# Reworked tail of the attention pipeline: a dedicated schedule for the last two heads, new PSUM bank assignments for the last head, and finer-grained final adds and stores

A Trainium2 kernel in raw Bass, reviewed for correctness before it was run.

## The reference

~~~python
import numpy as np
import jax
import jax.numpy as jnp
def _softmax(x, axis=-1):
    return jax.nn.softmax(x, axis=axis)
def _gelu(x):
    return jax.nn.gelu(x, approximate=True)
def _silu(x):
    return jax.nn.silu(x)
def _sigmoid(x):
    return jax.nn.sigmoid(x)
def _layernorm(x, axis=-1, eps=1e-05):
    m = jnp.mean(x, axis=axis, keepdims=True)
    v = jnp.var(x, axis=axis, keepdims=True)
    return (x - m) / jnp.sqrt(v + eps)
def _scatter_add(tgt, idx, src, axis=0):
    return tgt.at[idx].add(src)
def _segment_sum(src, seg, n):
    return jax.ops.segment_sum(src, seg, n)
kernel_name = 'mk_prb_d1_jaxref_r8_114a4e'
def setup_inputs(seed: int=0):
    np.random.seed(seed)
    _w = jnp.asarray
    def _L0_attn_setup():
        import jax, jax.numpy as jnp
        import numpy as np
        N_HEADS = 16
        HEAD_DIM = 128
        ROPE_BASE = 10000.0
        def _apply_rope(x, start_pos):
            B, T, H, Dh = x.shape
            half = Dh // 2
            inv_freq = 1.0 / ROPE_BASE ** (jnp.arange(0, Dh, 2, dtype=jnp.float32) / Dh)
            pos = jnp.arange(T, dtype=jnp.float32) + start_pos
            ang = pos[:, None] * inv_freq[None, :]
            cos = jnp.cos(ang)[None, :, None, :].astype(x.dtype)
            sin = jnp.sin(ang)[None, :, None, :].astype(x.dtype)
            x1 = x[..., 0::2]
            x2 = x[..., 1::2]
            r1 = x1 * cos - x2 * sin
            r2 = x1 * sin + x2 * cos
            return jnp.stack([r1, r2], axis=-1).reshape(B, T, H, Dh)
        key = jax.random.key(seed)
        k0, k1, k2, k3, k4 = jax.random.split(key, 5)
        B, T, D = (2, 256, 256)
        d_lat = 128
        x = jax.random.normal(k0, (B, T, D), dtype=jnp.float32)
        wq = jax.random.normal(k1, (D, N_HEADS * HEAD_DIM), dtype=jnp.float32) / np.sqrt(D)
        w_down = jax.random.normal(k2, (D, d_lat), dtype=jnp.float32) / np.sqrt(D)
        w_up = jax.random.normal(k3, (d_lat, 2 * N_HEADS * HEAD_DIM), dtype=jnp.float32) / np.sqrt(d_lat)
        wo = jax.random.normal(k4, (N_HEADS * HEAD_DIM, D), dtype=jnp.float32) / np.sqrt(N_HEADS * HEAD_DIM)
        return {'x': x, 'wq': wq, 'w_down': w_down, 'w_up': w_up, 'wo': wo}
    _L0_attn_in = _L0_attn_setup()
    def _L0_ffn_setup():
        import jax, jax.numpy as jnp
        import numpy as np
        B, S, D = (2, 256, 256)
        E, H, TOP_K = (8, 176, 2)
        SH = 176
        ROUTED_SCALE = 2.5
        key = jax.random.key(seed)
        ks = jax.random.split(key, 8)
        std = 0.02
        return {'x': jax.random.normal(ks[0], (B, S, D), jnp.float32), 'gate_w': jax.random.normal(ks[1], (E, D), jnp.float32) * std, 'w1': jax.random.normal(ks[2], (E, D, H), jnp.float32) * std, 'w3': jax.random.normal(ks[3], (E, D, H), jnp.float32) * std, 'w2': jax.random.normal(ks[4], (E, H, D), jnp.float32) * std, 'sw1': jax.random.normal(ks[5], (D, SH), jnp.float32) * std, 'sw3': jax.random.normal(ks[6], (D, SH), jnp.float32) * std, 'sw2': jax.random.normal(ks[7], (SH, D), jnp.float32) * std}
    _L0_ffn_in = _L0_ffn_setup()
    _d = {'L0_attn_x': _L0_attn_in['x'], 'L0_attn_wq': _L0_attn_in['wq'], 'L0_attn_w_down': _L0_attn_in['w_down'], 'L0_attn_w_up': _L0_attn_in['w_up'], 'L0_attn_wo': _L0_attn_in['wo'], 'L0_ffn_gate_w': _L0_ffn_in['gate_w'], 'L0_ffn_w1': _L0_ffn_in['w1'], 'L0_ffn_w2': _L0_ffn_in['w2'], 'L0_ffn_w3': _L0_ffn_in['w3'], 'L0_ffn_sw1': _L0_ffn_in['sw1'], 'L0_ffn_sw2': _L0_ffn_in['sw2'], 'L0_ffn_sw3': _L0_ffn_in['sw3']}
    _x0 = _d['L0_attn_x']
    _d['L0_attn_x'] = jax.random.normal(jax.random.fold_in(jax.random.key(seed), 1), (4, 512, 256), dtype=_x0.dtype)
    del _x0
    return _d
def reference(L0_attn_x, L0_attn_wq, L0_attn_w_down, L0_attn_w_up, L0_attn_wo, L0_ffn_gate_w, L0_ffn_w1, L0_ffn_w2, L0_ffn_w3, L0_ffn_sw1, L0_ffn_sw2, L0_ffn_sw3):
    def _L0_attn_ref(x, wq, w_down, w_up, wo):
        import jax, jax.numpy as jnp
        import numpy as np
        N_HEADS = 16
        HEAD_DIM = 128
        ROPE_BASE = 10000.0
        def _apply_rope(x, start_pos):
            B, T, H, Dh = x.shape
            half = Dh // 2
            inv_freq = 1.0 / ROPE_BASE ** (jnp.arange(0, Dh, 2, dtype=jnp.float32) / Dh)
            pos = jnp.arange(T, dtype=jnp.float32) + start_pos
            ang = pos[:, None] * inv_freq[None, :]
            cos = jnp.cos(ang)[None, :, None, :].astype(x.dtype)
            sin = jnp.sin(ang)[None, :, None, :].astype(x.dtype)
            x1 = x[..., 0::2]
            x2 = x[..., 1::2]
            r1 = x1 * cos - x2 * sin
            r2 = x1 * sin + x2 * cos
            return jnp.stack([r1, r2], axis=-1).reshape(B, T, H, Dh)
        B, T, D = x.shape
        H, Dh = (N_HEADS, HEAD_DIM)
        scale = Dh ** (-0.5)
        q = (x @ wq).reshape(B, T, H, Dh)
        c_kv = x @ w_down
        kv_up = (c_kv @ w_up).reshape(B, T, H, 2 * Dh)
        k, v = (kv_up[..., :Dh], kv_up[..., Dh:])
        q = _apply_rope(q, 0)
        k = _apply_rope(k, 0)
        scores = jnp.einsum('bqhd,bkhd->bhqk', q, k) * scale
        causal = jnp.tril(jnp.ones((T, T), dtype=bool))
        scores = jnp.where(causal[None, None, :, :], scores, jnp.float32(-jnp.inf))
        attn = jax.nn.softmax(scores, axis=-1)
        out = jnp.einsum('bhqk,bkhd->bqhd', attn, v).reshape(B, T, H * Dh)
        return out @ wo
    def _L0_ffn_ref(x, gate_w, w1, w2, w3, sw1, sw2, sw3):
        import jax, jax.numpy as jnp
        import numpy as np
        B, S, D = (2, 256, 256)
        E, H, TOP_K = (8, 176, 2)
        SH = 176
        ROUTED_SCALE = 2.5
        b, s, d = x.shape
        xt = x.reshape(b * s, d)
        scores = jax.nn.sigmoid(xt @ gate_w.T)
        top_scores, top_idx = jax.lax.top_k(scores, TOP_K)
        top_scores = top_scores / (jnp.sum(top_scores, axis=-1, keepdims=True) + 1e-20)
        top_scores = top_scores * ROUTED_SCALE
        combine = jnp.sum(jax.nn.one_hot(top_idx, E, dtype=xt.dtype) * top_scores[..., None], axis=1)
        h = jnp.einsum('td,edh->eth', xt, w1)
        u = jnp.einsum('td,edh->eth', xt, w3)
        y = jnp.einsum('eth,ehd->etd', jax.nn.silu(h) * u, w2)
        routed = jnp.einsum('etd,te->td', y, combine)
        shared = jax.nn.silu(xt @ sw1) * (xt @ sw3) @ sw2
        return (routed + shared).reshape(b, s, d)
    x = L0_attn_x
    xn = _layernorm(x, axis=-1)
    x = x + _L0_attn_ref(xn, L0_attn_wq, L0_attn_w_down, L0_attn_w_up, L0_attn_wo) + _L0_ffn_ref(xn, L0_ffn_gate_w, L0_ffn_w1, L0_ffn_w2, L0_ffn_w3, L0_ffn_sw1, L0_ffn_sw2, L0_ffn_sw3)
    return x
_drawn_inputs = setup_inputs
def setup_inputs(seed=0):
    import zlib
    import numpy as np
    out = dict(_drawn_inputs(seed))
    spreads = {}
    factors = {'L0_ffn_gate_w': 11.015,
     'L0_ffn_sw1': 4.159,
     'L0_ffn_sw2': 4.117,
     'L0_ffn_sw3': 4.12,
     'L0_ffn_w1': 3.604,
     'L0_ffn_w2': 3.566,
     'L0_ffn_w3': 3.572}
    for name, (base, spread) in spreads.items():
        noise = np.random.default_rng([zlib.crc32(name.encode()), seed]).standard_normal(out[name].shape)
        drawn = base * np.exp(spread * noise) if base else spread * noise
        out[name] = jnp.asarray(drawn.astype(out[name].dtype))
    for name, factor in factors.items():
        out[name] = (out[name] * factor).astype(out[name].dtype)
    return out
~~~

## The kernel before

This version passed the check below.

Parts that the change does not touch are left out, as marked.

~~~python
from contextlib import ExitStack
import concourse.bass as bass
import numpy as np
from concourse import mybir
B, T, D = 4, 512, 256
H, DH, DL = 16, 128, 128
E, HID, TOP_K = 8, 176, 2
ROUTED_SCALE = 2.5
ROPE_BASE = 10000.0
EPS = 1e-5
SCALE = DH ** -0.5
P = 128
KD = D // P
NT = T // P
TT = B * NT
PAIRS = H // 2
HIDDEN = (E + 1) * HID
HTILES = -(-HIDDEN // P)
FPAIRS = -(-HTILES // 2)
SLOTS = H * B
LEAD = 4
CPARTS = 3
GX = DL + E
BIG = 1e30
DX = D + 2
GROUPS = TT // 2
RTILES = (TOP_K * B * T + E * (P - 1)) // P
STILES = TT
FTILES = STILES + RTILES
F_AT = -1
F_LAST = F_AT + FTILES - 1
UP = 2 * HID
W13, W2C = KD * UP, 2 * D
FCOLS = W13 + W2C
REST, HALF = HID - P, P // 2
PART = [slice(0, W13), slice(W13, FCOLS)]
# ... lines 37 to 41 left out
ALU = mybir.AluOpType
ACT = mybir.ActivationFunctionType
AX = mybir.AxisListType
WQ, WK, WUV, WO = 0, 512, 768, 1024
ATTN_COLS = 1536
W1, W3, W2 = 0, 512, 1024
FFN_COLS = 1536
PT_AT = [0, 512, 896, 1152]
PR_AT = [0, 128, 384, 768]
PROBS = 1280
# ... lines 52 to 54 left out
def moe_attention_kernel(nc, x_d, attn_d, ffn_d, wdown_d, gate_d, cos_d, sin_d, mask_d, ident_d,
                         iota_d, sel_d, out_d):
    with ExitStack() as ctx:
        def sb(name, shape, dt=F32):
            return ctx.enter_context(nc.sbuf_tensor(name, shape, dt))
        def ps(name, shape):
            return ctx.enter_context(nc.psum_tensor(name, shape, F32))
        def sem(name):
            return ctx.enter_context(nc.semaphore(name))
        xs_d = nc.dram_tensor("xs_sorted", (RTILES * P, DX), F32).ap()
        ys_d = nc.dram_tensor("ys_tokens", (1 + P + TT * P, D), F32).ap()
        ws_d = nc.dram_tensor("expert_parts", (E, P, 2 * FCOLS), F32).ap()
# ... lines 67 to 174 left out
        N_CONST, N_TABLE = 4, 3
# ... lines 176 to 194 left out
        def exists(m):
            return 0 <= m < SLOTS
        def where(m):
            return (m // 8) % 2, (m % 8) // 2, m % 2
        def prep(s):
# ... lines 200 to 208 left out
        def pro_batch(s):
            return s + LEAD + 1 if 0 <= s + LEAD + 1 < B else None
        PICK_AT, PLACE_AT = 0, 2
        RAW_DMAS = [0]
        for e in (E, *range(E)):
            RAW_DMAS.append(RAW_DMAS[-1] + (2 * len(cuts(e * HID, HID, 2 * P)) if e < E else 0))
            RAW_DMAS.append(RAW_DMAS[-1] + sum(n * len(cuts(e * HID + a, m, P)) for n, a, m in ((1, 0, P), (2, P, REST))))
        RAW_DMAS = RAW_DMAS[2:]
        def part_steps(s):
            n = s + 3 - (s >= 1)
            return (n,) if 0 <= n < 2 * E and s != 1 else ()
        BY_POOL = tuple(n for s in range(PICK_AT - 2, PLACE_AT + 1) for n in part_steps(s))
        SCATTERS = {PLACE_AT + 1 + n: 3 + (n % 5 == 4) for n in range(10)}
        def scatter_steps(s):
            n = sum(m for at, m in SCATTERS.items() if at < s)
            return range(n, n + SCATTERS.get(s, 0))
        BACK = {F_LAST + 3: (4, 5), F_LAST + 4: (6, 7), F_LAST + 5: (0, 1), F_LAST + 6: (2, 3)}
        ADDS = {57: (4,), 58: (5,), 59: (6,), 60: (7, 0), 61: (1,), 62: (2,), 63: (3,)}
        ADD_ORDER = [g for at in sorted(ADDS) for g in ADDS[at]]
        def last_head(g, s):
            return max(m for m in range(s - 1) if where(m)[1] == g // 2)
        def groups_added(b):
            return 1 + max(ADD_ORDER.index(g) for g in (2 * b, 2 * b + 1))
        def moves_rows(s):
            return s in SCATTERS
        def sums_keys(s):
            return moves_rows(s) or s in (-3,)
        def late(m):
            return m > F_LAST + 1
        def u_parts_of(m):
            if m < SLOTS - 1:
                return ((0, T, u_bank, 4 * m + 4),)
            return (0, T // 2, u_bank, 4 * m + 2), (T // 2, T, s_bank[0], 4 * m + 4)
        def turn_bank(m, j):
            return f_bank if late(m) and j % 2 else pt_bank
        def back_steps(s):
            return BACK.get(s, ())
        block = ctx.enter_context(nc.Block())
        @block.sync
        def _(sp):
            def expert_up(e):
                up = raw_f[:, 0:W13].rearrange("p (k w n) -> p k w n", k=KD, w=2)
                for a, z in cuts(e * HID, HID, 2 * P):
                    for w, base in enumerate((W1, W3)):
                        src = ffn_d[a // (2 * P)][:, base:base + 2 * D].rearrange("p (k n) -> p k n", k=KD)
                        at = a % (2 * P)
                        sp.dma_start(up[:, :, w, a - e * HID:z - e * HID],
                                     src[:, :, at:at + z - a]).then_inc(ld_raw if e < E else ld_up, 16)
            def expert_down(e):
                for c in range(2):
                    first, rows = e * HID + c * P, min(P, HID - c * P)
                    for a, z in cuts(first, rows, P):
                        src = ffn_d[a // (2 * P)][a % P:a % P + z - a, W2 + a // P % 2 * D:W2 + a // P % 2 * D + D]
                        for row in (0, HALF)[:c + 1]:
                            sp.dma_start(raw_f[row + a - first:row + z - first, W13 + c * D:W13 + c * D + D],
                                         src).then_inc(ld_raw, 16)
            for i in range(0, NT, 2):
                sp.dma_start(acc[:, i, :], x_d[0][i * P:i * P + P, :]).then_inc(ld_x0[i], 16)
            for b in range(B):
                if b > 0:
                    sp.dma_start(acc[:, NT * b:NT * b + NT, :],
                                 x_d[b].rearrange("(i p) d -> p i d", p=P)).then_inc(ld_x[b], 16)
                if b == 0:
# ... lines 272 to 347 left out
            for s in range(-LEAD, SLOTS):
                if s in (-4, -3, -2):
                    zero_rows(s + 4)
                if s == -LEAD:
                    expert_step(0)
                for n in part_steps(s):
# ... lines 354 to 357 left out
                if s == PICK_AT:
                    zero_sums()
                if r == 5 and q + 1 < PAIRS:
                    attn_weights(q + 1)
                for g in back_steps(s):
                    sp.wait_ge(ulo_ok, s)
                    results_in(g)
                f = ffn_tile(s)
                if f is None:
                    continue
                if f == STILES - 1:
                    rows_in(0)
                    rows_in(1)
                t = routed(f)
                if t is not None:
                    rows_in(t + 2)
                if f >= STILES - 1:
                    weights_in(f + 1 - STILES, 0)
                    weights_in(f + 1 - STILES, 1)
            for b in (0, 2, 1):
                sp.wait_ge(add_ok, NT * (SLOTS - 8 + 2 * b + 2))
                sp.wait_ge(yadd_ok, groups_added(b))
                sp.dma_start(out_d[b].rearrange("(i p) d -> p i d", p=P),
                             acc[:, NT * b:NT * b + NT, :]).then_inc(st_out, 16)
            for h in range(2):
                sp.wait_ge(add_ok, NT * SLOTS - 2 + 2 * h)
                sp.wait_ge(yadd_ok, groups_added(3))
                sp.dma_start(out_d[3][T // 2 * h:T // 2 * (h + 1)].rearrange("(i p) d -> p i d", p=P),
                             acc[:, 3 * NT + 2 * h:3 * NT + 2 * h + 2, :]).then_inc(st_out, 16)
            sp.wait_ge(st_out, 16 * (B + 1))
        @block.tensor
        def _(pe):
            def product(out, pairs, start, stop, **kw):
                n = 0
                for (a_hi, a_lo), (b_hi, b_lo) in pairs:
                    for a, b in ((a_hi, b_hi), (a_hi, b_lo), (a_lo, b_hi)):
                        last = pe.matmul(out, a, b, start=start and n == 0,
                                         stop=stop and n == 3 * len(pairs) - 1, **kw)
                        n += 1
                return last
            def value_output(bank):
                for hp in range(2):
                    last = pe.matmul(bank[:, hp * D:hp * D + D], raw_a[:, WUV + hp * DL:WUV + hp * DL + DL],
                                     raw_a[:, WO + hp * D:WO + hp * D + D], start=True, stop=True)
                last.then_inc(m_ok, 1)
            def x_rows(b, k, bank):
                for i in range(NT):
                    pe.wait_ge(xn_ok, NT * b + i + 1)
                    last = pe.transpose(bank[:, i * P:i * P + P], xn[:, NT * b + i, k * P:k * P + P], ident[:, :])
                last.then_inc(xt_ok, 1)
            def x_of(b):
                return [(xn_hi[:, k, b * T:b * T + T], xn_lo[:, k, b * T:b * T + T]) for k in range(KD)]
            def latent(b, bank):
                pe.wait_ge(xlo_ok, KD * (b + 1))
                product(bank, [((wd_hi[:, k, 0:DL], wd_lo[:, k, 0:DL]), x_of(b)[k]) for k in range(KD)],
                        True, True).then_inc(ct_ok, 1)
            def latent_rows(b):
                for i in range(NT):
                    x = [(hi[:, i * P:i * P + P], lo[:, i * P:i * P + P]) for hi, lo in x_of(b)]
                    last = product(three[:, i, :] if i < 3 else rows_bank[:, 0:GX],
                                   [(x[k], (wd_hi[:, k, :], wd_lo[:, k, :])) for k in range(KD)], True, True)
                last.then_inc(c_ok, 1)
            def ranks():
                pe.wait_ge(chosen_ok, 1)
                pe.wait_ge(add_ok, 2)
                pe.matmul(rank_bank[:, 0:TT * E], before[:, :], chosen[:, :], start=True, stop=False, skip_group_check=True)
                for d in range(1, TT + 1):
# ... lines 425 to 432 left out
            def project(m, which):
# ... lines 434 to 441 left out
                if which == 0:
# ... lines 443 to 447 left out
                    prods = [((wa_hi[:, par, WQ + 256 * k + c:WQ + 256 * k + c + DH],
                               wa_lo[:, par, WQ + 256 * k + c:WQ + 256 * k + c + DH]), x_of(b)[k])
                             for k in range(KD)]
                else:
                    pe.wait_ge(swap_ok, 2 * m + 1)
                    pe.wait_ge(cosm_ok[0], m + 1)
                    c = WK + hp * DH
                    prods = [((wa_hi[:, par, c:c + DH], wa_lo[:, par, c:c + DH]),
                              (ct_hi[:, b * T:b * T + T], ct_lo[:, b * T:b * T + T]))]
                product(qk_bank[:, :], prods, True, True).then_inc(proj_ok, 1)
            def scores(m, i):
                if not exists(m):
                    return
                k = NT - 1 - i
                if k == 0:
                    for which in range(2):
                        pe.wait_ge(rhi_ok[which], m + 1)
                        pe.wait_ge(rlo_ok[which], m + 1)
                need(pe, exp_ok, 4 * m + k - 1)
                n, q = (i + 1) * P, slice(i * P, i * P + P)
                product(s_bank[i % 2][:, 0:n],
                        [((qk_hi[:, m % 2, 0, q], qk_lo[:, m % 2, 0, q]),
                          (qk_hi[:, m % 2, 1, 0:n], qk_lo[:, m % 2, 1, 0:n]))], True, True).then_inc(score_ok, 1)
            def transposes(m, j):
                if not exists(m):
                    return
                if j == 0:
                    pe.wait_ge(exp_ok, 4 * (m + 1))
                if m == 0 and j == 0:
                    pe.wait_ge(xlo_ok, KD * B)
                if late(m) and (j or late(m - 1)):
                    if not late(m - 1) and j == 1:
                        pe.wait_ge(yev_ok, RTILES)
                    pe.wait_ge(ptlo_ok, 4 * m + j - 1)
                else:
                    need(pe, ptlo_ok, 4 * m + j)
                for i in range(j, NT):
                    a = PR_AT[i] + j * P
                    last = pe.transpose(turn_bank(m, j)[:, (i - j) * P:(i - j + 1) * P], probs[:, m % 2, a:a + P],
                                        ident[:, :])
                last.then_inc(pt_ok, 1)
            def weighted(m, j):
                if not exists(m):
                    return
                if j == 0:
                    need(pe, ulo_ok, m)
                if m == 0:
                    pe.wait_ge(clo_ok, B)
                pe.wait_ge(ptlo_ok, 4 * m + j + 1)
                _, b, _ = where(m)
                t, at = NT * b + j, PT_AT[j] - j * P
                for a, z, bank, done in u_parts_of(m):
                    first = max(a, j * P)
                    if first < z:
                        last = product(bank[:, first - a:z - a], [((c_hi[:, t, :], c_lo[:, t, :]),
                                                                   (pt_hi[:, at + first:at + z], pt_lo[:, at + first:at + z]))],
                                       j == 0, 4 * m + j + 1 == done)
                last.then_inc(w_ok, 1)
            def head_output(m, h):
                if not exists(m):
                    return
                par, b, hp = where(m)
                if h == 0 or m == SLOTS - 1:
                    pe.wait_ge(ulo_ok, m + 1 + h)
                if h == 0:
                    pe.wait_ge(m_lo_ok, m // 8 + 1)
                    if m % 8 == 3 and m // 8 + 1 < PAIRS:
                        pe.wait_ge(m_lo_ok, m // 8 + 2)
                if m == 0:
                    pe.wait_ge(ctlo_ok, B)
                    pe.wait_ge(tanh_ok, B)
                if m == PICK_AT + 1 and h == 0:
                    pe.wait_ge(rcopy_ok, 1)
                need(pe, add_ok, NT * (m - 1) + 2 * h + 2)
                c = slice(hp * D, hp * D + D)
                for n in range(2):
                    t = slice((2 * h + n) * P, (2 * h + n + 1) * P)
                    last = product(out_bank[h][:, n, :], [((u_hi[:, t], u_lo[:, t]), (m_hi[:, par, c], m_lo[:, par, c]))],
                                   n == 0, n == 1, skip_group_check=True)
                last.then_inc(d_ok, 1)
            def bank_free(f):
                if f <= STILES:
                    need(pe, ysh_ok, f)
                else:
                    pe.wait_ge(yev_ok, f - STILES)
            def sorted_rows(f):
                t = routed(f)
                if t is None:
                    return
                bank_free(f)
                pe.wait_ge(ld_xs[t % 2], 16 * (t // 2 + 1))
                for k in range(KD):
                    last = pe.transpose(f_bank[:, k * P:k * P + P], xs[:, t % 2, k * P:k * P + P], ident[:, :])
                last.then_inc(fx_ok, 1)
            def hidden(f):
                if f is None:
                    return
                t = routed(f)
                if t is None:
# ... lines 547 to 551 left out
                    x = [(xn_hi[:, k, f * P:f * P + P], xn_lo[:, k, f * P:f * P + P]) for k in range(KD)]
                else:
                    pe.wait_ge(xslo_ok, t + 1)
                    pe.wait_ge(ld_w13, 16 * (t + 1))
                    x = [(xs_hi[:, k * P:k * P + P], xs_lo[:, k * P:k * P + P]) for k in range(KD)]
                w = [(wt[:, 0, k * UP:k * UP + UP], wt[:, 1, k * UP:k * UP + UP]) for k in range(KD)]
                product(f_bank[:, 0:UP], list(zip(x, w)), True, True).then_inc(hu_ok, 1)
            def hidden_rows(f):
                if f is None:
# ... lines 561 to 565 left out
            def expert_output(f):
# ... lines 567 to 575 left out
                if t is None:
                    w = [(wt[:, 0, W13 + c * D:W13 + c * D + D], wt[:, 1, W13 + c * D:W13 + c * D + D]) for c in range(2)]
                    x = [(g_hi[:, c * P:c * P + P], g_lo[:, c * P:c * P + P]) for c in range(2)]
                    product(f_bank[:, 0:D], list(zip(x, w)), True, True).then_inc(y_ok, 1)
                    return
                w = [wt[:, i, W13:W13 + D] for i in range(2)]
                product(f_bank[:, 0:D], [((g_hi[:, 0:P], g_lo[:, 0:P]), w)], True, False)
                pe.matmul(f_bank[:, 0:D], g_lo[:, P:2 * P], wt[:, 0, W13 + D:FCOLS], start=False, stop=False)
                pe.matmul(f_bank[:, 0:D], g_lo[:, P:2 * P], wt[:, 1, W13 + D:FCOLS], start=False,
                          stop=True).then_inc(y_ok, 1)
            def batch_rows(s):
                b = pro_batch(s)
                if b is None:
                    return
                pe.wait_ge(clo_ok, b)
                pe.wait_ge(tanh_ok, b)
                x_rows(b, 0, u_bank)
                x_rows(b, 1, pt_bank)
            def batch_latents(s):
                b = pro_batch(s)
                if b is None:
                    return
                pe.wait_ge(ctlo_ok, b)
                latent(b, latent_bank)
                pe.wait_ge(clo_ok, b)
                pe.wait_ge(tanh_ok, b)
                latent_rows(b)
            for s in range(-LEAD, SLOTS):
                if late(s):
                    scores(s + 1, 0)
                    transposes(s, 3)
                    weighted(s, 0)
                    project(s + 3, 1)
                    scores(s + 2, 3)
                    weighted(s, 1)
                    transposes(s + 1, 0)
                    weighted(s, 2)
                    weighted(s, 3)
                    transposes(s + 1, 1)
                    scores(s + 2, 2)
                    project(s + 4, 0)
                    scores(s + 2, 1)
                    transposes(s + 1, 2)
                    head_output(s, 0)
                    head_output(s, 1)
                    continue
                f = ffn_tile(s)
                q, r = prep(s)
                scores(s + 1, 0)
                weighted(s, 0)
                sorted_rows(f)
                project(s + 3, 1)
                transposes(s, 3)
                scores(s + 2, 3)
                weighted(s, 1)
                hidden(f)
                scores(s + 2, 2)
                transposes(s + 1, 0)
                weighted(s, 2)
                weighted(s, 3)
                if s > -LEAD:
                    batch_latents(s - 1)
                if r == 3:
                    pe.wait_ge(ld_a, 16 * (q + 1))
                    pe.wait_ge(add_ok, NT * (s - 1) + 2)
                    value_output(out_bank[0][:, :, :].rearrange("p n d -> p (n d)"))
                if s == PICK_AT + 1:
# ... lines 643 to 661 left out
        def _(ac):
            def m_parts(p_count, parity, bank):
                ac.wait_ge(m_ok, p_count)
                ac.activation(m_hi[:, parity, :], bank, ACT.Copy).then_inc(m_hi_ok, 1)
            def x_high(b, k, bank):
                ac.wait_ge(xt_ok, KD * b + k + 1)
                ac.activation(xn_hi[:, k, b * T:b * T + T], bank[:, :], ACT.Copy).then_inc(xhi_ok, 1)
            def latent(b, bank):
                ac.wait_ge(ct_ok, b + 1)
                ac.activation(ct_hi[:, b * T:b * T + T], bank, ACT.Copy).then_inc(cthi_ok, 1)
            def latent_rows(b):
                ac.wait_ge(c_ok, b + 1)
# ... lines 674 to 682 left out
            for i in range(1, NT, 2):
                ac.dma_start(acc[:, i, :], x_d[0][i * P:i * P + P, :]).then_inc(ld_x0[i], 16)
            std_of(0)
            ac.wait_ge(ld_const, 16 * N_CONST)
# ... lines 687 to 713 left out
            def swap(m, which):
# ... lines 715 to 718 left out
                for half in range(2):
                    last = ac.activation(swapped[64 * half:64 * half + 64, which, :],
                                         qk_bank[64 - 64 * half:128 - 64 * half, :], ACT.Copy)
                last.then_inc(swap_ok, 1)
            def rot_parts(m, which):
                if not exists(m):
# ... lines 725 to 728 left out
            def exps(m, i):
# ... lines 730 to 737 left out
                ac.activation(probs[:, m % 2, PR_AT[i]:PR_AT[i] + n], s_bank[i % 2][:, 0:n], ACT.Exp,
                              bias=nbias[:, m % 2, i:i + 1], scale=-1.0,
                              accum_out=sums[:, m % 4, i:i + 1]).then_inc(exp_ok, 1)
            def pt_parts(m, j):
                if not exists(m):
                    return
                if m > 0:
                    ac.wait_ge(w_ok, 4 * (m - 1) + j + 1)
                ac.wait_ge(pt_ok, 4 * m + j + 1)
                n = T - j * P
                ac.activation(pt_hi[:, PT_AT[j]:PT_AT[j] + n], turn_bank(m, j)[:, 0:n], ACT.Copy).then_inc(pthi_ok, 1)
            def u_parts(m):
                if not exists(m):
                    return
                need(ac, d_ok, 2 * m)
                for a, z, bank, done in u_parts_of(m):
                    ac.wait_ge(w_ok, done)
                    ac.activation(u_hi[:, a:z], bank[:, 0:z - a], ACT.Copy).then_inc(uhi_ok, 1)
            def sorted_parts(f):
                t = routed(f)
# ... lines 758 to 799 left out
            for s in range(-LEAD, SLOTS):
# ... lines 801 to 820 left out
                exps(s + 1, 0)
                pt_parts(s, 3)
                swap(s + 3, 1)
                exps(s + 2, 3)
                tanh(f)
                rot_parts(s + 3, 0)
                pt_parts(s + 1, 0)
                if s > -LEAD:
                    batch_latents(b1)
                u_parts(s)
                weights(s)
                exps(s + 2, 2)
                g_parts(f)
                rot_parts(s + 3, 1)
                pt_parts(s + 1, 1)
                if s >= 0:
                    for n in part_steps(s):
                        expert_parts(n)
                if s == -LEAD:
                    latent(b1, latent_bank)
                swap(s + 4, 0)
                if s == -LEAD:
                    for k in range(KD):
                        x_high(1, k, s_bank[k])
                    latent_rows(b1)
                    shared_parts(0)
                    shared_parts(1)
                elif b is not None:
                    x_high(b, 0, u_bank)
                    x_high(b, 1, pt_bank)
                if s < 0:
                    for n in part_steps(s):
                        expert_parts(n)
        @block.gpsimd
        def _(pool):
            pool.memset(raw_f[:, W13 + D:FCOLS], 0.0).then_inc(zero_ok, 1)
            pool.memset(g[:, :], 0.0).then_inc(zero_ok, 1)
            pool.memset(u_lo[:, 0:DX].bitcast(U32), 0).then_inc(zero_ok, 1)
            pool.memset(tiles_of[:, :, 0:E], 0.0).then_inc(const_ok, 1)
            pool.memset(ones[:, :], 1.0).then_inc(const_ok, 1)
            pool.wait_ge(ld_const, 16 * N_CONST)
            pool.tensor_scalar(iota_e[:, :], iota[:, :], 1.0, -float(E), ALU.mult, ALU.add).then_inc(const_ok, 1)
            for n in range(2):
                pool.tensor_scalar(steps_r[:, n, :], iota[:, :], float(P), float(n * E * P), ALU.mult,
                                   ALU.add).then_inc(const_ok, 1)
            for n in range(5):
                pool.tensor_scalar(steps_t[:, n, :], iota[:, :], 1.0, float(n * E), ALU.mult,
                                   ALU.add).then_inc(const_ok, 1)
            def weights_low(q):
                pool.wait_ge(wa_hi_ok, q + 1)
                pool.tensor_tensor(wa_lo[:, q % 2, :], raw_a[:, 0:WUV], f32(wa_hi[:, q % 2, :]),
                                   ALU.subtract).then_inc(wa_lo_ok, 1)
# ... lines 873 to 883 left out
            def sin_product(m, which):
                if not exists(m):
                    return
                pool.wait_ge(swap_ok, 2 * m + which + 1)
                if which == 1:
                    pool.wait_ge(rot_ok[0], m + 1)
                pool.tensor_tensor(swapped[:, which, :], swapped[:, which, :], sin_t[:, :],
                                   ALU.mult).then_inc(sinm_ok[which], 1)
            def rotate(m, which):
                if not exists(m):
                    return
                pool.wait_ge(cosm_ok[which], m + 1)
                pool.wait_ge(sinm_ok[which], m + 1)
                pool.tensor_tensor(rot[:, which, :], rot[:, which, :], swapped[:, which, :],
# ... lines 898 to 930 left out
            def row_homes(f):
# ... lines 932 to 937 left out
                pool.tensor_scalar(home[:, t % 4:t % 4 + 1], xs[:, t % 2, D:D + 1], first_id[:, 0:1], None,
                                   ALU.max).then_inc(home_ok, 1)
            def add_routed(group, s):
                pool.wait_ge(ld_rows[group], 16)
                pool.wait_ge(add_ok, NT * (last_head(group, s) + 1))
                a = acc[:, 2 * group:2 * group + 2, :]
                pool.tensor_tensor(a, a, xn[:, 2 * group:2 * group + 2, 0:D], ALU.add).then_inc(yadd_ok, 1)
            for s in range(-LEAD, SLOTS):
                if late(s):
# ... lines 947 to 987 left out
        def _(ve):
# ... lines 989 to 1027 left out
            def normalised(b):
                for t in range(NT * b, NT * b + NT):
                    ve.tensor_scalar(xn[:, t, 0:D], acc[:, t, :], mv[:, t, 0:1],
                                     rstd[:, 0, t:t + 1], ALU.subtract, ALU.mult).then_inc(xn_ok, 1)
            def x_low(b, k, bank):
                ve.wait_ge(xhi_ok, KD * b + k + 1)
                ve.tensor_tensor(xn_lo[:, k, b * T:b * T + T], bank[:, :],
                                 f32(xn_hi[:, k, b * T:b * T + T]), ALU.subtract).then_inc(xlo_ok, 1)
            def latent_low(b, bank):
                ve.wait_ge(cthi_ok, b + 1)
                ve.tensor_tensor(ct_lo[:, b * T:b * T + T], bank,
                                 f32(ct_hi[:, b * T:b * T + T]), ALU.subtract).then_inc(ctlo_ok, 1)
            def latent_rows(b):
# ... lines 1041 to 1043 left out
                ve.tensor_tensor(c_lo[:, t, :], rows_bank[:, 0:DL], f32(c_hi[:, t, :]),
                                 ALU.subtract).then_inc(clo_ok, 1)
            def m_parts(p_count, parity, bank):
                ve.wait_ge(m_hi_ok, p_count)
                ve.tensor_tensor(m_lo[:, parity, :], bank, f32(m_hi[:, parity, :]),
# ... lines 1049 to 1141 left out
            def cos_product(m, which):
                if not exists(m):
                    return
                ve.wait_ge(swap_ok, 2 * m + which + 1)
                need(ve, rlo_ok[which], m)
                ve.tensor_tensor(rot[:, which, :], qk_bank[:, :], cos_t[:, :], ALU.mult).then_inc(cosm_ok[which], 1)
            def rotate(m, which):
                if not exists(m):
                    return
                ve.wait_ge(cosm_ok[which], m + 1)
                ve.wait_ge(sinm_ok[which], m + 1)
                ve.tensor_tensor(rot[:, which, :], rot[:, which, :], swapped[:, which, :],
                                 ALU.add).then_inc(rot_ok[which], 1)
            def row_max(m, i):
                if not exists(m):
                    return
                ve.wait_ge(score_ok, 4 * m + NT - i)
                n = (i + 1) * P
                a = s_bank[i % 2][:, 0:n]
                ve.tensor_tensor_reduce(a, a, mask[:, T - n:T], -SCALE, 3e38, ALU.add, ALU.min,
                                        nbias[:, m % 2, i:i + 1]).then_inc(max_ok, 1)
            def invert_sums(m):
                if not exists(m):
                    return
                ve.wait_ge(exp_ok, 4 * m + NT)
                ve.reciprocal(rsum[:, m % 4, :], sums[:, m % 4, :]).then_inc(rsum_ok, 1)
            def pt_parts(m, j):
                if not exists(m):
                    return
                ve.wait_ge(pthi_ok, 4 * m + j + 1)
                n = T - j * P
                c = slice(PT_AT[j], PT_AT[j] + n)
                ve.tensor_tensor(pt_lo[:, c], turn_bank(m, j)[:, 0:n], f32(pt_hi[:, c]), ALU.subtract).then_inc(ptlo_ok, 1)
            def u_parts(m):
                if not exists(m):
                    return
                if m == 0:
                    ve.wait_ge(st_zero, 16 * 3)
                for n, (a, z, bank, _) in enumerate(u_parts_of(m)):
                    ve.wait_ge(uhi_ok, m + 1 + n)
                    ve.tensor_tensor(u_lo[:, a:z], bank[:, 0:z - a], f32(u_hi[:, a:z]), ALU.subtract).then_inc(ulo_ok, 1)
            def add_head(m, h):
                if not exists(m):
                    return
                b = where(m)[1]
                ve.wait_ge(d_ok, 2 * m + h + 1)
                ve.wait_ge(rsum_ok, m + 1)
                need(ve, add_ok, steps["adds"] - 2)
                need(ve, ysh_ok, steps["shared"])
                if m >= SLOTS - 8 and 2 * b in ADD_ORDER[:4]:
                    ve.wait_ge(yadd_ok, groups_added(b))
                for n in range(2):
                    i = 2 * h + n
                    a = acc[:, NT * b + i, :]
                    ve.scalar_tensor_tensor(out=a, in0=out_bank[h][:, n, :], scalar=rsum[:, m % 4, i:i + 1], in1=a,
                                            op0=ALU.mult, op1=ALU.add).then_inc(add_ok, 1)
                steps["adds"] += 2
            def expert_parts(n):
                if n in BY_POOL:
                    return
                ve.wait_ge(part_hi_ok, n + 1)
                c = PART[n % 2]
                ve.tensor_tensor(raw_f[:, c].bitcast(F32R), raw_f[:, c], f32(split[:, 0:c.stop - c.start]),
                                 ALU.subtract).then_inc(part_lo_ok, 1)
            def sorted_parts(f):
                t = routed(f)
                if t is None:
                    return
                ve.wait_ge(xshi_ok, t + 1)
                ve.tensor_tensor(xs_lo[:, :], f_bank[:, 0:D], f32(xs_hi[:, :]), ALU.subtract).then_inc(xslo_ok, 1)
            def gate_h(f):
                if f is None:
                    return
# ... lines 1215 to 1224 left out
                if routed(f) is not None:
                    last = ve.tensor_tensor(g[:, P + HALF:P + HALF + REST], gated[:, P:HID],
                                            f_bank[:, HID + P:UP], ALU.mult)
                last.then_inc(g_ok, 1)
            def g_parts(f):
                if f is None:
                    return
                ve.wait_ge(ghi_ok, f + 1)
                ve.tensor_tensor(g_lo[:, :], f_bank[:, 0:2 * P], f32(g_hi[:, :]), ALU.subtract).then_inc(glo_ok, 1)
            def add_shared(f):
                if f is None or routed(f) is not None:
                    return
                ve.wait_ge(y_ok, f + 1)
                need(ve, add_ok, steps["adds"])
                a = acc[:, f, :]
                ve.scalar_tensor_tensor(out=a, in0=f_bank[:, 0:D], scalar=0.5, in1=a, op0=ALU.mult,
                                        op1=ALU.add).then_inc(ysh_ok, 1)
                steps["shared"] += 1
            for s in range(-LEAD, SLOTS + 1):
                if late(s):
                    row_max(s + 1, 0)
                    pt_parts(s, 2)
                    pt_parts(s, 3)
                    add_head(s - 1, 1)
                    rotate(s + 3, 0)
                    row_max(s + 2, 3)
                    cos_product(s + 3, 1)
                    pt_parts(s + 1, 0)
                    u_parts(s)
                    row_max(s + 2, 2)
                    invert_sums(s + 1)
                    pt_parts(s + 1, 1)
                    row_max(s + 2, 1)
                    add_head(s, 0)
                    cos_product(s + 4, 0)
                    continue
                f, b, b1 = ffn_tile(s), pro_batch(s), pro_batch(s - 1)
                q, r = prep(s)
                row_max(s + 1, 0)
                pt_parts(s, 2)
                add_shared(ffn_tile(s - 1))
                add_head(s - 1, 1)
                for n in part_steps(s - 1):
                    expert_parts(n)
# ... lines 1269 to 1346 left out
def _constants():
# ... lines 1348 to 1353 left out
    iota = np.tile(np.arange(E, dtype=np.float32), (P, 1))
# ... lines 1355 to 1357 left out
    sel = np.where(np.tile(chosen, (CPARTS, 1)), bf16_one, np.uint16(0))
# ... lines 1359 to 1361 left out
def kernel(**inputs):
# ... lines 1363 to 1375 left out
    aps = {name: nc.dram_tensor(f"in_{name}", v.shape, mybir.dt.from_np(v.dtype), kind="ExternalInput").ap()
           for name, v in ins.items()}
    out = nc.dram_tensor("out", (B, T, D), F32, kind="ExternalOutput").ap()
# ... lines 1379 to 1383 left out
~~~

## The change

The change shortens the kernel's tail, where nothing is left to overlap with the last head. The tensor and vector engines get a `last_heads` sequence for slots 62 and 63. It lets the last head's third transpose use the idle `s_bank[1]`, and accumulates its two query halves in `qk_bank` and `s_bank[0]`. The last head's output is signalled per 128-row tile, so each residual add starts as soon as its own tile is ready. The final two tiles are stored separately, one from the scalar queue and one from the sync queue.

~~~diff
--- before.py
+++ after.py
@@ -237,10 +237,12 @@
             return m > F_LAST + 1
         def u_parts_of(m):
             if m < SLOTS - 1:
                 return ((0, T, u_bank, 4 * m + 4),)
-            return (0, T // 2, u_bank, 4 * m + 2), (T // 2, T, s_bank[0], 4 * m + 4)
+            return (0, T // 2, qk_bank, 4 * m + 1), (T // 2, T, s_bank[0], 4 * m + 2)
         def turn_bank(m, j):
+            if m == SLOTS - 1 and j == 2:
+                return s_bank[1]
             return f_bank if late(m) and j % 2 else pt_bank
         def back_steps(s):
             return BACK.get(s, ())
         block = ctx.enter_context(nc.Block())
@@ -378,14 +380,15 @@
                 sp.wait_ge(add_ok, NT * (SLOTS - 8 + 2 * b + 2))
                 sp.wait_ge(yadd_ok, groups_added(b))
                 sp.dma_start(out_d[b].rearrange("(i p) d -> p i d", p=P),
                              acc[:, NT * b:NT * b + NT, :]).then_inc(st_out, 16)
-            for h in range(2):
-                sp.wait_ge(add_ok, NT * SLOTS - 2 + 2 * h)
-                sp.wait_ge(yadd_ok, groups_added(3))
-                sp.dma_start(out_d[3][T // 2 * h:T // 2 * (h + 1)].rearrange("(i p) d -> p i d", p=P),
-                             acc[:, 3 * NT + 2 * h:3 * NT + 2 * h + 2, :]).then_inc(st_out, 16)
-            sp.wait_ge(st_out, 16 * (B + 1))
+            sp.wait_ge(add_ok, NT * SLOTS - 2)
+            sp.wait_ge(yadd_ok, groups_added(3))
+            sp.dma_start(out_d[3][0:T // 2].rearrange("(i p) d -> p i d", p=P),
+                         acc[:, 3 * NT:3 * NT + 2, :]).then_inc(st_out, 16)
+            sp.wait_ge(add_ok, NT * SLOTS)
+            sp.dma_start(out_d[3][T - P:T], acc[:, TT - 1, :]).then_inc(st_out, 16)
+            sp.wait_ge(st_out, 16 * (B + 2))
         @block.tensor
         def _(pe):
             def product(out, pairs, start, stop, **kw):
                 n = 0
@@ -477,16 +480,31 @@
                     pe.wait_ge(xlo_ok, KD * B)
                 if late(m) and (j or late(m - 1)):
                     if not late(m - 1) and j == 1:
                         pe.wait_ge(yev_ok, RTILES)
-                    pe.wait_ge(ptlo_ok, 4 * m + j - 1)
+                    if m < SLOTS - 1 or j != 2:
+                        pe.wait_ge(ptlo_ok, 4 * m + j - 1)
                 else:
                     need(pe, ptlo_ok, 4 * m + j)
                 for i in range(j, NT):
                     a = PR_AT[i] + j * P
                     last = pe.transpose(turn_bank(m, j)[:, (i - j) * P:(i - j + 1) * P], probs[:, m % 2, a:a + P],
                                         ident[:, :])
                 last.then_inc(pt_ok, 1)
+            def weighted_last(j, half):
+                m = SLOTS - 1
+                if j == 0 and half == 0:
+                    pe.wait_ge(swap_ok, 2 * m + 2)
+                    pe.wait_ge(cosm_ok[1], m + 1)
+                pe.wait_ge(ptlo_ok, 4 * m + j + 1)
+                t, at = NT * where(m)[1] + j, PT_AT[j] - j * P
+                a, z, bank, _ = u_parts_of(m)[half]
+                first = max(a, j * P)
+                last = product(bank[:, first - a:z - a], [((c_hi[:, t, :], c_lo[:, t, :]),
+                                                           (pt_hi[:, at + first:at + z], pt_lo[:, at + first:at + z]))],
+                               j == 0, j == 2 * half + 1)
+                if j == 2 * half + 1:
+                    last.then_inc(w_ok, 1)
             def weighted(m, j):
                 if not exists(m):
                     return
                 if j == 0:
@@ -495,15 +513,11 @@
                     pe.wait_ge(clo_ok, B)
                 pe.wait_ge(ptlo_ok, 4 * m + j + 1)
                 _, b, _ = where(m)
                 t, at = NT * b + j, PT_AT[j] - j * P
-                for a, z, bank, done in u_parts_of(m):
-                    first = max(a, j * P)
-                    if first < z:
-                        last = product(bank[:, first - a:z - a], [((c_hi[:, t, :], c_lo[:, t, :]),
-                                                                   (pt_hi[:, at + first:at + z], pt_lo[:, at + first:at + z]))],
-                                       j == 0, 4 * m + j + 1 == done)
-                last.then_inc(w_ok, 1)
+                product(u_bank[:, j * P:T], [((c_hi[:, t, :], c_lo[:, t, :]),
+                                              (pt_hi[:, at + j * P:at + T], pt_lo[:, at + j * P:at + T]))],
+                        j == 0, j == NT - 1).then_inc(w_ok, 1)
             def head_output(m, h):
                 if not exists(m):
                     return
                 par, b, hp = where(m)
@@ -523,8 +537,10 @@
                 for n in range(2):
                     t = slice((2 * h + n) * P, (2 * h + n + 1) * P)
                     last = product(out_bank[h][:, n, :], [((u_hi[:, t], u_lo[:, t]), (m_hi[:, par, c], m_lo[:, par, c]))],
                                    n == 0, n == 1, skip_group_check=True)
+                    if m == SLOTS - 1 and n == 0:
+                        last.then_inc(d_ok, 1)
                 last.then_inc(d_ok, 1)
             def bank_free(f):
                 if f <= STILES:
                     need(pe, ysh_ok, f)
@@ -599,9 +615,33 @@
                 latent(b, latent_bank)
                 pe.wait_ge(clo_ok, b)
                 pe.wait_ge(tanh_ok, b)
                 latent_rows(b)
-            for s in range(-LEAD, SLOTS):
+            def last_heads():
+                s, m = SLOTS - 2, SLOTS - 1
+                scores(m, 0)
+                transposes(s, 3)
+                weighted(s, 0)
+                weighted(s, 1)
+                transposes(m, 0)
+                weighted(s, 2)
+                weighted(s, 3)
+                transposes(m, 1)
+                transposes(m, 2)
+                weighted_last(0, 0)
+                weighted_last(0, 1)
+                transposes(m, 3)
+                head_output(s, 0)
+                head_output(s, 1)
+                weighted_last(1, 0)
+                for j in range(1, NT):
+                    weighted_last(j, 1)
+                head_output(m, 0)
+                head_output(m, 1)
+            for s in range(-LEAD, SLOTS - 1):
+                if s == SLOTS - 2:
+                    last_heads()
+                    continue
                 if late(s):
                     scores(s + 1, 0)
                     transposes(s, 3)
                     weighted(s, 0)
@@ -850,8 +890,11 @@
                     x_high(b, 1, pt_bank)
                 if s < 0:
                     for n in part_steps(s):
                         expert_parts(n)
+            ac.wait_ge(add_ok, NT * SLOTS - 1)
+            ac.wait_ge(yadd_ok, groups_added(3))
+            ac.dma_start(out_d[3][T - 2 * P:T - P], acc[:, TT - 2, :]).then_inc(st_out, 16)
         @block.gpsimd
         def _(pool):
             pool.memset(raw_f[:, W13 + D:FCOLS], 0.0).then_inc(zero_ok, 1)
             pool.memset(g[:, :], 0.0).then_inc(zero_ok, 1)
@@ -1183,17 +1226,19 @@
             def add_head(m, h):
                 if not exists(m):
                     return
                 b = where(m)[1]
-                ve.wait_ge(d_ok, 2 * m + h + 1)
+                ve.wait_ge(d_ok, 2 * m + h + 1 if m < SLOTS - 1 else 2 * m + 2 * h + 1)
                 ve.wait_ge(rsum_ok, m + 1)
                 need(ve, add_ok, steps["adds"] - 2)
                 need(ve, ysh_ok, steps["shared"])
                 if m >= SLOTS - 8 and 2 * b in ADD_ORDER[:4]:
                     ve.wait_ge(yadd_ok, groups_added(b))
                 for n in range(2):
                     i = 2 * h + n
                     a = acc[:, NT * b + i, :]
+                    if m == SLOTS - 1 and n == 1:
+                        ve.wait_ge(d_ok, 2 * m + 2 * h + 2)
                     ve.scalar_tensor_tensor(out=a, in0=out_bank[h][:, n, :], scalar=rsum[:, m % 4, i:i + 1], in1=a,
                                             op0=ALU.mult, op1=ALU.add).then_inc(add_ok, 1)
                 steps["adds"] += 2
             def expert_parts(n):
@@ -1239,9 +1284,28 @@
                 a = acc[:, f, :]
                 ve.scalar_tensor_tensor(out=a, in0=f_bank[:, 0:D], scalar=0.5, in1=a, op0=ALU.mult,
                                         op1=ALU.add).then_inc(ysh_ok, 1)
                 steps["shared"] += 1
-            for s in range(-LEAD, SLOTS + 1):
+            def last_heads():
+                s, m = SLOTS - 2, SLOTS - 1
+                row_max(m, 0)
+                pt_parts(s, 2)
+                pt_parts(s, 3)
+                add_head(s - 1, 1)
+                pt_parts(m, 0)
+                u_parts(s)
+                invert_sums(m)
+                for j in range(1, NT):
+                    pt_parts(m, j)
+                add_head(s, 0)
+                add_head(s, 1)
+                u_parts(m)
+                add_head(m, 0)
+                add_head(m, 1)
+            for s in range(-LEAD, SLOTS - 1):
+                if s == SLOTS - 2:
+                    last_heads()
+                    continue
                 if late(s):
                     row_max(s + 1, 0)
                     pt_parts(s, 2)
                     pt_parts(s, 3)
~~~

## The check

The check is the build for the chip, then a run in the instruction-level simulator with its race detector on. The run must end, and the outputs must be finite and agree with the reference within bounds. The ways it can end:

A. it passes
B. a data race: two accesses to the same memory (SBUF, PSUM or DRAM) that nothing orders, a PSUM bank conflict among them
C. a semaphore race: a wait that different increments can meet, or an increment or clear that is not ordered with a wait and can change what the wait sees
D. deadlock or hang: instructions wait on each other for ever, whether the build finds the cycle, the simulator stops, or the run times out
E. NaN or inf turns up in an output or on the way
F. wrong values: finite, but they differ from the reference by more than the check allows
G. a read of memory that was never written or still holds another tile's data, or an access out of bounds
H. the build refuses the kernel: no space, an operand or instruction that the hardware rules do not allow, or a check of the builder such as low-precision accumulation
I. the chip stops the program with an error

## The review, before the run

Constants: SLOTS = 64, NT = 4, RTILES = 39, F_LAST = 53, so every slot above 54 is late. In `last_heads`, s = 62 and m = 63.

**Coverage.** The vector loop used to run to s = 64. `last_heads` still contains `row_max(63,0)`, `pt_parts(62,2..3)`, `pt_parts(63,0..3)`, `u_parts` of both heads, `invert_sums(63)`, and `add_head` from (61,1) to (63,1). On PE, every `project` and `scores` call dropped has a slot above 63. Nothing is lost.

**w_ok.** It stands at 252 after `weighted(62,3)`. `weighted_last` increments only at `j == 2 * half + 1`, giving 253 and 254. `u_parts_of(63)` waits for `4 * m + 1` = 253 and `4 * m + 2` = 254. `pt_parts(63,j)` needs at most 252. Safe.

**d_ok.** It is 126 after head 62. Head 63 adds four. `add_head` waits 127 and 128, then 129 and 130. The counts match.

**add_ok and st_out.** The stores wait for 254, 255 and 256, which match tiles 12–13, 14 and 15. Six stores give 96 = `16 * (B + 2)`, which no smaller set of increments can reach. `groups_added(3)` is 4, and group 7 is the fourth in `ADD_ORDER`. Safe.

**qk_bank.** Its last readers are `swap(63,1)` and `cos_product(63,1)`. PE waits `swap_ok` 128 and `cosm_ok[1]` 64 first. Safe.

**s_bank[0] and s_bank[1].** The last readers are `exps(63,0)` and `exps(63,1)`. `transposes(63,0)` waits `exp_ok` 256 before either bank is reused, so dropping the `ptlo_ok` wait for j = 2 is sound. Both `pt_parts` functions go through `turn_bank`, so they read the new bank.

**pt_bank and f_bank.** `transposes(63,0)`, `(63,1)` and `(63,3)` wait `ptlo_ok` 251, 252 and 254, which cover the bank's previous user each time. Safe.

**Slices.** Half 0 uses pt columns 0:256 and 512:640. Half 1 uses 256:512, 640:896, 896:1152 and 1152:1280. All agree with `PT_AT`, and start and stop fall on the first and last j.

**Deadlock.** PE's `transposes(63,3)` needs `pt_parts(63,1)`. That waits for `weighted(62,1)` and `transposes(63,1)`, both earlier on PE. `head_output(62,1)` needs `add_head(61,1)`, which the vector engine reaches before `pt_parts(63,0)`. `u_parts(63)` on ACT needs `d_ok` 126, which PE issues before `weighted_last(1,0)`. No cycle was found; the hidden scalar late branch is unchanged.

**out_bank, the place that deserves least trust.** `out_bank[h]` is [128, 2, 256] fp32, or 2 KiB per partition: exactly one PSUM bank. The old code gave one `d_ok` after both n, so PE was finished with the bank before DVE read it.

Now `if m == SLOTS - 1 and n == 0: last.then_inc(d_ok, 1)` releases DVE at 127. DVE then reads `out_bank[h][:, 0, :]` through `in0=out_bank[h][:, n, :]`. PE has no wait between n = 0 and n = 1, so it goes straight on to three matmuls into `out_bank[h][:, 1, :]`.

The columns are disjoint, but bank and partitions are the same. The 128 wait orders only the second add; nothing orders the first add's read against the n = 1 writes. The same happens for h = 1 at 129 and 130. The Trainium skill's PSUM page says a TensorE write and a VectorE access to one bank and quadrant must not overlap even at disjoint columns; the hardware reports a collision and the reader can get wrong data.

The rest of the visible code respects this. The half split of head 63 uses two banks although disjoint columns of one would have sufficed by address, and every other visible release to ACT or DVE comes after PE's last write to the bank. A race detector that covers PSUM bank conflicts should report this pair. It would pass only if the detector compares byte ranges alone.

**Numerics.** n = 1 has no start flag, but n = 0's start cleared the bank's bits, so it overwrites as before. The arithmetic is unchanged.

Chances: A 0.26, B 0.64, C 0.02, D 0.03, E 0.01, F 0.01, G 0.01, H 0.01, I 0.01.

Forecast: B

## The result

The version failed with a data race.

~~~text
PsumBankConflict: PSUM bank conflict (core 0): DVE READ(out_acc0) and the earlier PE WRITE(out_acc0) both use PSUM bank 6, partitions 0-31, and nothing orders them: the earlier instruction is PE instruction #4514 and engine DVE is only synchronized with PE instructions through #4511. Two engines may not access one 2048-byte PSUM bank within the same 32-partition quadrant at the same time, reads included and whether or not their bytes overlap (here partitions 0-127 on PE and 0-127 on DVE): the bank is one single-ported RAM per partition and the hardware does not arbitrate. On trn2 the NEFF runs to completion and NRT reports TRAINIUM_NC_ERROR_TYPE_PSUM_COLLISION (NRT_EXEC_COMPLETED_WITH_ERR, code 1004), a colliding read can return corrupted data and a colliding Activation or DVE write is mostly dropped; measured for every pairing of a PE write, an Activation read or write and a DVE read or write in one block, clean across quadrants and across banks. Order the two with a semaphore wait, or put them on different banks. (neuron-cc's scheduler fences such pairs, in a pass concourse does not run; Tile serializes the accesses to each PSUM bank.)
Prior Instruction I-7824 :  PE Matmult out=[dt.float32@out_acc0_set+256:[[512, 128], [1, 256]]] in=[dt.float32r@m_hi_set+768:[[1024, 128], [1, 256]], dt.float32r@u_lo_set+128:[[512, 128], [1, 128]]] start_tensor_calc=False stop_tensor_calc=True tile_size=(128, 128) tile_position=(0, 0)  update:S[d_ok]++1
Current Instruction I-15922 : DVE TensorScalarPtr wait:S[yadd_ok]>=4 out=[dt.float32@acc_set+3072:[[4096, 128], [1, 256]]] in=[dt.float32@out_acc0_set:[[512, 128], [1, 256]], dt.float32@rsum_set+12:[[16, 128], [1, 1]], dt.float32@acc_set+3072:[[4096, 128], [1, 256]]] op0=AluOpType.mult reverse0=False op1=AluOpType.add reverse1=False apply_transpose=False is_tensor_scalar_addr=False is_scalar_tensor_tensor=True is_tensor_tensor_scan=False negate_second_output=False  update:S[add_ok]++1
~~~

## The repair

A later version passed the same check. Against the failing version:

~~~diff
--- before.py
+++ after.py
@@ -237,18 +237,19 @@
             return m > F_LAST + 1
         def u_parts_of(m):
             if m < SLOTS - 1:
                 return ((0, T, u_bank, 4 * m + 4),)
             return (0, T // 2, qk_bank, 4 * m + 1), (T // 2, T, s_bank[0], 4 * m + 2)
         def turn_bank(m, j):
             if m == SLOTS - 1 and j == 2:
                 return s_bank[1]
             return f_bank if late(m) and j % 2 else pt_bank
+        last_bank = (pt_bank, f_bank, u_bank, s_bank[1])
         def back_steps(s):
             return BACK.get(s, ())
         block = ctx.enter_context(nc.Block())
         @block.sync
         def _(sp):
             def expert_up(e):
                 up = raw_f[:, 0:W13].rearrange("p (k w n) -> p k w n", k=KD, w=2)
                 for a, z in cuts(e * HID, HID, 2 * P):
                     for w, base in enumerate((W1, W3)):
@@ -526,26 +527,30 @@
                 if h == 0:
                     pe.wait_ge(m_lo_ok, m // 8 + 1)
                     if m % 8 == 3 and m // 8 + 1 < PAIRS:
                         pe.wait_ge(m_lo_ok, m // 8 + 2)
                 if m == 0:
                     pe.wait_ge(ctlo_ok, B)
                     pe.wait_ge(tanh_ok, B)
                 if m == PICK_AT + 1 and h == 0:
                     pe.wait_ge(rcopy_ok, 1)
+                c = slice(hp * D, hp * D + D)
+                if m == SLOTS - 1:
+                    for n in range(2):
+                        t = slice((2 * h + n) * P, (2 * h + n + 1) * P)
+                        product(last_bank[2 * h + n][:, 0:D], [((u_hi[:, t], u_lo[:, t]), (m_hi[:, par, c], m_lo[:, par, c]))],
+                                True, True).then_inc(d_ok, 1)
+                    return
                 need(pe, add_ok, NT * (m - 1) + 2 * h + 2)
-                c = slice(hp * D, hp * D + D)
                 for n in range(2):
                     t = slice((2 * h + n) * P, (2 * h + n + 1) * P)
                     last = product(out_bank[h][:, n, :], [((u_hi[:, t], u_lo[:, t]), (m_hi[:, par, c], m_lo[:, par, c]))],
                                    n == 0, n == 1, skip_group_check=True)
-                    if m == SLOTS - 1 and n == 0:
-                        last.then_inc(d_ok, 1)
                 last.then_inc(d_ok, 1)
             def bank_free(f):
                 if f <= STILES:
                     need(pe, ysh_ok, f)
                 else:
                     pe.wait_ge(yev_ok, f - STILES)
             def sorted_rows(f):
                 t = routed(f)
                 if t is None:
@@ -1221,30 +1226,32 @@
                 if m == 0:
                     ve.wait_ge(st_zero, 16 * 3)
                 for n, (a, z, bank, _) in enumerate(u_parts_of(m)):
                     ve.wait_ge(uhi_ok, m + 1 + n)
                     ve.tensor_tensor(u_lo[:, a:z], bank[:, 0:z - a], f32(u_hi[:, a:z]), ALU.subtract).then_inc(ulo_ok, 1)
             def add_head(m, h):
                 if not exists(m):
                     return
                 b = where(m)[1]
-                ve.wait_ge(d_ok, 2 * m + h + 1 if m < SLOTS - 1 else 2 * m + 2 * h + 1)
+                last = m == SLOTS - 1
+                if not last:
+                    ve.wait_ge(d_ok, 2 * m + h + 1)
                 ve.wait_ge(rsum_ok, m + 1)
                 need(ve, add_ok, steps["adds"] - 2)
                 need(ve, ysh_ok, steps["shared"])
                 if m >= SLOTS - 8 and 2 * b in ADD_ORDER[:4]:
                     ve.wait_ge(yadd_ok, groups_added(b))
                 for n in range(2):
                     i = 2 * h + n
                     a = acc[:, NT * b + i, :]
-                    if m == SLOTS - 1 and n == 1:
-                        ve.wait_ge(d_ok, 2 * m + 2 * h + 2)
-                    ve.scalar_tensor_tensor(out=a, in0=out_bank[h][:, n, :], scalar=rsum[:, m % 4, i:i + 1], in1=a,
+                    if last:
+                        ve.wait_ge(d_ok, 2 * m + i + 1)
+                    ve.scalar_tensor_tensor(out=a, in0=last_bank[i][:, 0:D] if last else out_bank[h][:, n, :], scalar=rsum[:, m % 4, i:i + 1], in1=a,
                                             op0=ALU.mult, op1=ALU.add).then_inc(add_ok, 1)
                 steps["adds"] += 2
             def expert_parts(n):
                 if n in BY_POOL:
                     return
                 ve.wait_ge(part_hi_ok, n + 1)
                 c = PART[n % 2]
                 ve.tensor_tensor(raw_f[:, c].bitcast(F32R), raw_f[:, c], f32(split[:, 0:c.stop - c.start]),
                                  ALU.subtract).then_inc(part_lo_ok, 1)
~~~

## Which parts matter

Each of these was run through the same check:

- only the part of the repair at lines 246 to 246 (from `def back_steps(s):`) of the failing version: failed with a data race, as before
- only the part of the repair at lines 541 to 542 (from `if m == SLOTS - 1 and n == 0:`) of the failing version: deadlocked ("DeadlockException: Deadlock detected! / simulate(): machine quiescent with 5 timeline(s) still parked — deadlock: /   core 0 I-11106: parked on SemWait { wait: SyncWait { sync_type: semaphore, id: 194, ant_name: Some("add_ok"), wait_mode: sem_ge_imm, wait_value: Some(255), wait_reg: None }, receive_overhead_ns: 4 }")
- only the part of the repair at lines 1230 to 1230 (from `ve.wait_ge(d_ok, 2 * m + h + 1 if m < SLOTS - 1 else 2 * m + 2 * h + 1`) of the failing version: failed with a data race, as before
- the repair without its part at lines 535 to 536 (from `need(pe, add_ok, NT * (m - 1) + 2 * h + 2)`) of the failing version: deadlocked ("DeadlockException: Deadlock detected! / simulate(): machine quiescent with 7 timeline(s) still parked — deadlock: /   core 0 I-11106: parked on SemWait { wait: SyncWait { sync_type: semaphore, id: 194, ant_name: Some("add_ok"), wait_mode: sem_ge_imm, wait_value: Some(255), wait_reg: None }, receive_overhead_ns: 4 }")
- the repair without its part at lines 541 to 542 (from `if m == SLOTS - 1 and n == 0:`) of the failing version: passed the check
- the repair without its part at lines 1239 to 1241 (from `if m == SLOTS - 1 and n == 1:`) of the failing version: passed the check

## Why

**The fault.** It lies in the last head's per-tile signalling. In `head_output`, the change added `if m == SLOTS - 1 and n == 0: last.then_inc(d_ok, 1)`. In `add_head`, it made head 63 start on `2 * m + 2 * h + 1`. Both tiles of one half stayed in `out_bank[h][:, n, :]`.

**The bank.** The tool prints a row of 512 float32 for `out_acc0_set`, which is 2048 bytes, one whole PSUM bank. Tile n = 0 starts at element 0 and tile n = 1 at element 256. The bytes are disjoint; the bank and partitions 0–127 are shared.

**The order of events, from the printed operands.** The read adds into `acc_set+3072`. That is tile 12 (12 × 256), so b = 3, h = 0, n = 0. `rsum_set+12` is `m % 4` = 3, column 0, and the printed wait `yadd_ok` >= 4 is one that `add_head` makes only for `m >= SLOTS - 8`, so this is head 63.

The write goes to `out_acc0_set+256` from `u_lo_set+128`, the third matmul of n = 1. One `product` of one pair is three matmuls. #4511 therefore fits the last matmul of n = 0, which lifts `d_ok` from 126 to 127, and #4512–#4514 are n = 1.

The vector engine waited only for 127, so it is "only synchronized with PE instructions through #4511". PE has no wait between the tiles. The wait for 128 guards only the second add. The same pattern stands at 129 and 130 for h = 1; the printed message shows only h = 0.

**What cures it.** The cure is the new `head_output` block together with `last_bank = (pt_bank, f_bank, u_bank, s_bank[1])` and the add that reads `last_bank[i][:, 0:D]`. Each tile of head 63 is written to its own bank with `True, True` and its own `d_ok` increment. While the vector engine reads one bank, PE writes another, so this is a real cure.

The four banks are free by then. `wait_ge(ulo_ok, m + 1 + h)` waits for `u_parts(63)` (its first half when h = 0), which follows every `pt_parts` of head 63 and `u_parts(62)` in the vector engine's code. The `need` on `add_ok` can be skipped because head 63 no longer writes `out_bank`.

**What the part runs decide.**
- The definition of `last_bank` alone, and the part at 1230 alone, still race.
- Deleting 541–542 alone leaves two `d_ok` increments for head 63, ending at 128. PE's last one is in `head_output(63, 1)`. `add_head(63, 1)` waits for 129, which nothing supplies. `add_ok` stops at 254 and the scalar engine parks on 255.
- The repair without the new `head_output` block deadlocks for the same count: two increments against waits up to 130.
- With the rest of the repair in place, 541–542 may stay. The early `return` makes them dead code.
- The repair without 1239–1241 also passed. By the code, the adds for head 63 then read `out_bank`, which still holds head 62's product, while head 63's result sits unread in `last_bank`. That pass shows no race and no wrong value beyond the bounds. It does not show the right result.

**Not settled.** The bounds of the check and the size of that deviation are not shown. Nor is it shown whether the first read and the n = 1 matmuls overlapped in time.

## On a chip

Yes, it could do harm: the Trainium skill's PSUM page reports, measured on trn2, that a TensorE write and a VectorE read in one bank and quadrant raise `PSUM_COLLISION` even on disjoint columns, that the run completes with status 1004, and that colliding reads mostly return wrong data. The tool message agrees, saying that a colliding read can return corrupted data. The harm needs the two accesses to meet in time, which the code permits but no chip run shown confirms.

## The review in hindsight

The review was right in letter and in place. The deciding step was to size the buffer in bytes: "`out_bank[h]` is [128, 2, 256] fp32, or 2 KiB per partition: exactly one PSUM bank". It then asked what PE does after the early increment: "PE has no wait between n = 0 and n = 1". Its pair, the first add's read against the n = 1 matmuls, is the pair the tool printed, and its value of 127 agrees with #4511.

It also saw that correct counts for `d_ok` (126 plus four, waits 127 to 130) do not settle the matter, because 128 "orders only the second add". Counting alone would have closed this as safe.

It kept 0.26 for a pass in case the detector compares byte ranges alone. The stated check names a PSUM bank conflict under B but does not say whether disjoint bytes count, so the hedge was wider than the text called for.

## What to carry to other kernels

When one completion signal is split into several so that a reader can start earlier, work out which PSUM banks the producer still writes after the first signal. Disjoint columns are not enough: PE writes and vector or scalar engine accesses must be ordered per bank and 32-partition quadrant, or put in different banks. Recount the increments against every wait when removing a signal; here, deleting the early increment alone turned the race into a deadlock. A passing run is weak evidence that each changed line is right: the variant whose adds, by the code, still read the old bank passed too.
